# A change to a kernel

A Trainium2 kernel in raw Bass. Each change is traced through the code before it is run; then its result is given, and at the end why.

## The inputs

From the reference program:

~~~python
kernel_name = 'mk_xattn_seq_d4_seqx_r4_c09a52'
~~~

The reference program's inputs, by name, type and shape:

~~~text
x: float32 [8, 112, 256]
ctx_1024: float32 [8, 375, 256]
mask_Bx1xSxS2_ff0: float32 [8, 1, 112, 375]
L0_xattn_sa_ln_g: float32 [256]
L0_xattn_sa_ln_b: float32 [256]
L0_xattn_sa_in_w: float32 [768, 256]
L0_xattn_sa_in_b: float32 [768]
L0_xattn_sa_out_w: float32 [256, 256]
L0_xattn_sa_out_b: float32 [256]
L0_xattn_ca_q_ln_g: float32 [256]
L0_xattn_ca_q_ln_b: float32 [256]
L0_xattn_ca_kv_ln_g: float32 [256]
L0_xattn_ca_kv_ln_b: float32 [256]
L0_xattn_ca_in_w: float32 [768, 256]
L0_xattn_ca_in_b: float32 [768]
L0_xattn_ca_out_w: float32 [256, 256]
L0_xattn_ca_out_b: float32 [256]
L0_xattn_moe_ln_g: float32 [256]
L0_xattn_moe_ln_b: float32 [256]
L0_xattn_router_w: float32 [8, 256]
L0_xattn_router_b: float32 [8]
L0_xattn_e_fc1_w: float32 [8, 1024, 256]
L0_xattn_e_fc1_b: float32 [8, 1024]
L0_xattn_e_fc2_w: float32 [8, 256, 1024]
L0_xattn_e_fc2_b: float32 [8, 256]
L1_xattn_ln1a_g: float32 [256]
L1_xattn_ln1a_b: float32 [256]
L1_xattn_ln1b_g: float32 [256]
L1_xattn_ln1b_b: float32 [256]
L1_xattn_ln2a_g: float32 [256]
L1_xattn_ln2a_b: float32 [256]
L1_xattn_ln2b_g: float32 [256]
L1_xattn_ln2b_b: float32 [256]
L1_xattn_sa_qw: float32 [256, 256]
L1_xattn_sa_qb: float32 [256]
L1_xattn_sa_kw: float32 [256, 256]
L1_xattn_sa_kb: float32 [256]
L1_xattn_sa_vw: float32 [256, 256]
L1_xattn_sa_vb: float32 [256]
L1_xattn_sa_pw: float32 [256, 256]
L1_xattn_sa_pb: float32 [256]
L1_xattn_ca_qw: float32 [256, 256]
L1_xattn_ca_qb: float32 [256]
L1_xattn_ca_kw: float32 [256, 256]
L1_xattn_ca_kb: float32 [256]
L1_xattn_ca_vw: float32 [256, 256]
L1_xattn_ca_vb: float32 [256]
L1_xattn_ca_pw: float32 [256, 256]
L1_xattn_ca_pb: float32 [256]
L1_xattn_m1_w1: float32 [256, 1024]
L1_xattn_m1_b1: float32 [1024]
L1_xattn_m1_w2: float32 [1024, 256]
L1_xattn_m1_b2: float32 [256]
L1_xattn_m2_w1: float32 [256, 1024]
L1_xattn_m2_b1: float32 [1024]
L1_xattn_m2_w2: float32 [1024, 256]
L1_xattn_m2_b2: float32 [256]
L2_xattn_s1: float32 [256]
L2_xattn_wq_c: float32 [256, 16, 64]
L2_xattn_wk_c: float32 [256, 4, 64]
L2_xattn_wv_c: float32 [256, 4, 64]
L2_xattn_wo_c: float32 [1024, 256]
L2_xattn_s2: float32 [256]
L2_xattn_w1_1: float32 [256, 2048]
L2_xattn_w2_1: float32 [1024, 256]
L2_xattn_s3: float32 [256]
L2_xattn_wq_s: float32 [256, 16, 64]
L2_xattn_wk_s: float32 [256, 4, 64]
L2_xattn_wv_s: float32 [256, 4, 64]
L2_xattn_wo_s: float32 [1024, 256]
L2_xattn_s4: float32 [256]
L2_xattn_w1_2: float32 [256, 2048]
L2_xattn_w2_2: float32 [1024, 256]
L3_xattn_ln1_w: float32 [256]
L3_xattn_ln2_w: float32 [256]
L3_xattn_Wq: float32 [256, 1024]
L3_xattn_Wk: float32 [256, 256]
L3_xattn_Wv: float32 [256, 256]
L3_xattn_Wo: float32 [1024, 256]
L3_xattn_Wgate: float32 [256, 1024]
L3_xattn_Wup: float32 [256, 1024]
L3_xattn_Wdown: float32 [1024, 256]
~~~

## The kernel

This version passes the check below. Parts that the changes do not touch are left out, as marked.

~~~python
from contextlib import ExitStack
import numpy as np
import concourse.bass as bass
from concourse import mybir
F32 = mybir.dt.float32
I32 = mybir.dt.int32
F32R = mybir.dt.float32r
ALU = mybir.AluOpType
ACT = mybir.ActivationFunctionType
AX_X = mybir.AxisListType.X
P = 128
B, S, D = 8, 112, 256
# ... lines 13 to 85 left out
        self.nprobs = 8 if self.pairs and dh == 16 else 4
        self.out_at = D if self.out_bank == 6 else 0
        self.pieces = [x for s in sorted(self.plan) for x in self.plan[s]]
        self.bank_of = {x: i % len(self.w_banks) for i, x in enumerate(self.pieces)}
        self.early = [x for s in sorted(self.plan) if s < self.out_step for x in self.plan[s]]
    def bank_at(self, s):
        return (s % 3 if s < 14 else 2 * s - 28) if self.s_banks == 3 else s % self.s_banks
    def in_bank(self, bank, before=None):
        end = len(self.pieces) if before is None else self.pieces.index(before)
        return sum(self.bank_of[x] == bank for x in self.pieces[:end])
class Mlp:
    def __init__(self, name, kind, eps, act, out_bias=None, experts=1):
        self.name, self.kind, self.eps, self.act, self.out_bias, self.experts = name, kind, eps, act, out_bias, experts
BLOCKS = [
    Attn("L0_sa", 16, False, "ln", 1e-5, qkv_bias=True, out_bias=0, reads_ctx=True),
    Attn("L0_ca", 16, True, "ln", 1e-5, norm_ctx=True, qkv_bias=True, out_bias=1),
    Mlp("L0_moe", "ln", 1e-5, "gelu", experts=E),
    Attn("L1_sa", 16, False, "ln", 1e-6, mask="causal", qkv_bias=True, out_bias=2),
    Mlp("L1_m1", "ln", 1e-6, "gelu", out_bias=True),
    Attn("L1_ca", 16, True, "ln", 1e-6, qkv_bias=True, out_bias=3),
    Mlp("L1_m2", "ln", 1e-6, "gelu", out_bias=True),
    Attn("L2_ca", 64, True, "rms", 1e-6, qk="norm"),
    Mlp("L2_m1", "rms", 1e-6, "swiglu"),
    Attn("L2_sa", 64, False, "rms", 1e-6, qk="norm"),
    Mlp("L2_m2", "rms", 1e-6, "swiglu"),
    Attn("L3_ca", 64, True, "rms", 1e-6, norm_ctx=True, mask="input", qk="rope"),
    Mlp("L3_m", "rms", 1e-6, "silu"),
]
NROWS = 4
class Batch:
    def __init__(self, i, o):
        self.i, self.o = i, o
    def __add__(self, k):
        return Batch(self.i, self.o + k)
def parity(m):
    return (m if isinstance(m, int) else m.o) % 2
def pair(m):
    return m // 2 if isinstance(m, int) else m.i + m.o // 2
def starts():
    at = dict(ws=0, hs=0, spread=0, w=0, w0=0, w1=0, w2=0, w3=0, turn=0, pair=0, out=0, xn=0, cn=0, unit=0, masked=0, group=0, o=0, qk=0, ctx=0, mask=0, ff=0, silu=0, clip=0, xt=0, hh=0, wat=0, wml=0)
    rows = []
    for blk in BLOCKS:
        rows.append(dict(at))
        if isinstance(blk, Attn):
            at["w"] += B * len(blk.pieces)
            for w in range(4):
                at[f"w{w}"] += B * blk.in_bank(w)
            at["out"] += B
            at["xn"] += B
            at["cn"] += B * blk.norm_ctx
            at["unit"] += B * blk.units
            at["turn"] += B * blk.units * (not blk.keys_first)
            at["spread"] += B * 2 * (blk.dh == 16 and blk.cross)
            at["pair"] += B * 2 * blk.keys_first
            at["masked"] += B * blk.units * (blk.mask == "causal")
            at["group"] += B * H // HG // blk.wg
            at["o"] += B * blk.no
            at["qk"] += B * bool(blk.qk)
            at["ctx"] += B // 2 * (blk.cross and not blk.ahead or blk.reads_ctx)
            at["mask"] += B // 2 * (blk.mask == "input")
            at["wat"] += 1
        else:
            at["xn"] += B // 2
            at["out"] += B
            if blk.experts > 1:
                at["hh"] += 4
                continue
            at["ws"] += FC
            at["hs"] += B // 2
            at["ff"] += 2 * FC
            at["silu"] += 2 * FC * (blk.act == "silu")
            at["clip"] += 2 * FC * (blk.act == "swiglu")
            at["xt"] += 2
            at["hh"] += 4
            at["wml"] += 1
    rows.append(at)
    return rows
START = starts()
# ... lines 164 to 169 stand in the diff
    at, n = {}, 0
    def put(name, width):
        nonlocal n
        at[name] = n
        n += width
    for blk in BLOCKS:
        put(blk.name + "_g", DC)
        if blk.kind == "ln":
            put(blk.name + "_b", DC)
        if isinstance(blk, Attn):
            if blk.norm_ctx:
                put(blk.name + "_cg", DC)
                if blk.kind == "ln":
                    put(blk.name + "_cb", DC)
            if blk.qkv_bias:
                for x in "qkv":
                    put(blk.name + "_b" + x, DC)
        elif blk.act == "gelu" and blk.experts == 1:
            put(blk.name + "_b1", FC)
            put(blk.name + "_b2", DC)
    put("mask16", 8)
    put("mask16of64", 4)
    put("mask64", 2)
    put("ident", P)
    put("causal", S)
    put("cosq", 64)
    put("sinq", 64)
    put("cosk", KC * 64)
    put("sink", KC * 64)
    put("earlier", E * E)
    put("upper", S)
    put("ones", S)
    put("fulls", B * S // P)
    put("tiles", NT)
    put("rw", DC * E)
    return at, n
COL, NCOL = columns()
def attn_width(blk):
    return DC * blk.cq * P + 2 * DC * D + blk.cq * D
def mlp_width(blk):
    return DC * FF * (1 if blk.act == "gelu" else 2) + FC * D + (FC if blk.experts > 1 else 0)
def build(nc, x, ctx, mask, consts, rows, b2, rbias, rows_hbm, results_hbm, keys_hbm, values_hbm, attn_w, mlp_w, out):
    with ExitStack() as es:
        def sb(name, shape, dt=F32):
            return es.enter_context(nc.sbuf_tensor(name, shape, dt))
        def sem(name):
            return es.enter_context(nc.semaphore(name))
        X = sb("X", [S, B, D])
        cst = sb("cst", [P, NCOL])
        bias_rows = sb("bias_rows", [P, NROWS, D])
        rb_row = sb("rb_row", [P, B * E])
        craw = sb("craw", [KP, 2, KC, D])
        mask_sb = sb("mask_sb", [S, 2, T])
        xn = sb("xn", [S, D])
        qs = sb("qs", [P, DC, S])
        wat = sb("wat", [P, 5 * FF])
        wml = sb("wml", [P, 8 * FF + 2 * FC])
        vz = sb("vz", [P, 2, KC * H * 32])
        stat = sb("stat", [KP, KC * B, 6])
        ctx_mean, ctx_var = sb("ctx_mean", [KP, KC * B])[:, :], sb("ctx_var", [KP, KC * B])[:, :]
        ctx_rstd = {kind: sb("ctx_rstd_" + kind, [KP, KC * B])[:, :] for kind in ("ln", "rms")}
        var = sb("var", [P, 32])
        rstd = sb("rstd", [P, 32])
        newton = sb("newton", [P, 32])
        negmax = sb("negmax", [S, H])
        rowsum = sb("rowsum", [S, H])
        rinv = sb("rinv", [S, H])
        scratch = sb("scratch", [S, FF])
        xo = scratch[:, 2 * D:4 * D].rearrange("p (t d) -> p t d", t=2)
        sizes = dict(qz=2 * H * S, kT=2 * DC * T, pT=4 * KC * HG * S, probs=6 * 448, ms=2 * 448, oT=8 * S,
                     cn=KC * D, hT=DC * S, cT=DC * T, qt=FF, kt=KC * D, sq=FF)
        arena = sb("arena", [P, sum(sizes.values())])
        view, a0 = {}, 0
        for k, n in sizes.items():
            view[k] = arena[:, a0:a0 + n]
            a0 += n
        qz = view["qz"].rearrange("p (t h s) -> p t h s", t=2, h=H)
        kT = view["kT"].rearrange("p (t c k) -> p t c k", t=2, c=DC)
# ... lines 248 to 267 left out
        xT = in_arena(DC * B * S).rearrange("p (c n) -> p c n", c=DC)
# ... lines 269 to 284 left out
        before = in_arena(E * E, S).rearrange("p (i j) -> p i j", i=E)
# ... lines 286 to 309 left out
        ps = es.enter_context(nc.psum_tensor("ps", [P, 8, 512], F32))
# ... lines 311 to 315 left out
        ident = cs("ident", P)
# ... lines 317 to 325 left out
        out_full, out_done = sem("out_full"), sem("out_done")
# ... lines 327 to 369 left out
        last = None
# ... lines 371 to 472 left out
        def _(sp):
            def load_attn(n):
# ... lines 475 to 477 left out
                if i >= back:
                    sp.wait_ge(out_done, START[ATTN[i - back] + 1]["out"])
                sp.dma_start(wat[:, o:o + attn_width(blk)], attn_w[n]).then_inc(wat_loaded[i % 2], 16)
            def load_mlp(n):
                blk, half = BLOCKS[n], wml_half(n)
                i = MLPS.index(n)
                if i:
                    sp.wait_ge(out_done, START[MLPS[i - 1] + 1]["out"])
                sp.dma_start(wml[:, WH * half:WH * half + mlp_width(blk)], mlp_w[n]).then_inc(wml_loaded[half], 16)
            def load_context(n):
# ... lines 488 to 500 left out
                if PREV_CROSS.get(n) is not None:
                    sp.wait_ge(out_done, START[PREV_CROSS[n] + 1]["out"])
# ... lines 503 to 521 left out
            sp.dma_start(X[:, :, :], x.rearrange("b s d -> s b d")).then_inc(loaded, 16)
# ... lines 523 to 532 left out
            def load_tiles(n):
# ... lines 534 to 549 left out
                sp.wait_ge(out_done, START[n]["out"])
# ... lines 551 to 580 left out
            sp.wait_ge(out_done, START[-1]["out"])
            sp.dma_start(out.rearrange("b s d -> s b d"), X[:, :, :]).then_inc(stored, 16)
# ... lines 583 to 585 left out
        def _(pe):
            def attention(n):
# ... lines 588 to 591 left out
                def piece(m, name, outs_before):
# ... lines 593 to 596 left out
                    if outs_before is not None and blk.w_banks[blk.bank_of[name]] == blk.out_bank:
                        wait(pe, out_done, outs_before)
# ... lines 599 to 602 left out
                    if name == "XT":
                        pe.wait_ge(xn_ready, count(st["xn"], 1, m, 1))
                        for c in range(DC):
                            last = nc.tensor.transpose(ps[:, W_BANK, c * S:(c + 1) * S], xn[:, c * P:(c + 1) * P],
                                                       ident[0:S, 0:S])
                    elif name in ("CT0", "CT1"):
# ... lines 609 to 613 left out
                        for q in range(KC):
                            src = cn[0:KP, q] if blk.norm_ctx else craw[:, par, q]
                            last = nc.tensor.transpose(ps[:, W_BANK, q * KP:(q + 1) * KP], src[:, c * P:(c + 1) * P],
                                                       ident[0:KP, 0:KP])
# ... lines 618 to 642 left out
                    elif name in ("QT0", "QT1"):
# ... lines 644 to 646 left out
                        for r in range(4):
                            last = nc.tensor.transpose(ps[:, W_BANK, r * S:(r + 1) * S],
                                                       qt[0:S, (4 * i + r) * P:(4 * i + r + 1) * P], ident[0:S, 0:S])
                    elif name in ("KT0", "KT1"):
# ... lines 651 to 653 left out
                        for q in range(blk.kc):
                            last = nc.tensor.transpose(ps[:, W_BANK, q * blk.kp:(q + 1) * blk.kp],
                                                       kt[0:blk.kp, q, c * P:(c + 1) * P], ident[0:blk.kp, 0:blk.kp])
# ... lines 657 to 698 left out
                def turn(b, s):
# ... lines 700 to 702 left out
                    for i in range(blk.heads):
                        for q in range(blk.kc):
                            o = (i * blk.kc + q) * S
                            last = nc.tensor.transpose(ps[0:blk.kp, T_BANK + s % blk.t_banks, o:o + S],
                                                       buf[:, i * blk.nk + q * blk.kp:i * blk.nk + (q + 1) * blk.kp],
                                                       ident[0:S, 0:S])
                    last.then_inc(transposed, 1)
                def weigh(b, g):
# ... lines 711 to 717 left out
                    if g == blk.wg - 1:
                        wait(pe, o_done, count(st["o"], blk.no, b))
                        if blk.out_bank == O_BANK:
                            wait(pe, out_done, count(st["out"], 1, b))
# ... lines 722 to 756 left out
                for k, name in enumerate(blk.pieces):
                    if blk.w_banks[blk.bank_of[name]] < T_BANK and not waited:
                        wait(pe, out_done, st["out"])
                        waited = True
                    piece(0, name, None)
                if not waited:
                    wait(pe, out_done, st["out"])
# ... lines 764 to 779 left out
                        if not blk.keys_first and s == blk.out_step and b != 0:
                            project(b + -1, min(b + 1, B) if isinstance(b, int) else b + 1)
                        if more(b):
                            for name in blk.plan.get(s, []):
                                piece(b + 1, name, count(st["out"], 1, b) if name not in blk.early else None)
                batches(pe, body)
            def turn_tokens(n, b2_):
                pe.wait_ge(xn_ready, START[n]["xn"] + b2_ + 1)
                if b2_ >= SOON:
                    wait(pe, out_done, START[n]["out"])
                for c in range(DC):
                    for j in range(2):
                        last = nc.tensor.transpose(ps[:, token_bank(b2_), (c * 2 + j) * S:(c * 2 + j + 1) * S],
                                                   xnA[:, 2 * b2_ + j, c * P:(c + 1) * P], ident[0:S, 0:S])
                last.then_inc(h_full, 1)
            def feed_forward(n):
                blk, st = BLOCKS[n], START[n]
                mm = nc.tensor.matmul
                glu = blk.act != "gelu"
                def hidden(out, f, v, half):
                    whi, wlo = chunk_parts(f, 2 if glu else 1)
                    tokens = slice(half * HALF, (half + 1) * HALF)
                    for k2 in range(DC):
                        for i, (w, h) in enumerate(((wlo, 0), (whi, 0), (whi, 1))):
                            last = mm(out, w[:, k2, v], h_split_sb[:, h, k2, tokens], start=k2 == 0 and i == 0,
                                      stop=k2 == DC - 1 and i == 2)
                    return last
                def up(t):
                    f, half = UNITS[t]
                    unit = st["ff"] + t
                    if half == 0:
                        pe.wait_ge(w1_split, st["ws"] + f + 1)
                    if f == 0:
                        pe.wait_ge(h_split, st["hs"] + 2 * (half + 1))
                    if t == 1 and glu:
                        pe.wait_ge(h_done, st["hh"] + SOON)
                        if BLOCKS[n - 1].out_bank < T_BANK:
                            pe.wait_ge(out_done, st["out"])
                    if glu:
                        if t >= 2 and blk.act == "silu":
                            pe.wait_ge(f_read, st["silu"] + t - 1)
                        elif t >= 2:
                            pe.wait_ge(f_min, st["clip"] + t - 1)
                            pe.wait_ge(f_lin, st["clip"] + t - 1)
                        for v in range(2):
                            last = hidden(ps[:, 2 * (t % 2) + v, 0:HALF], f, v, half)
                    else:
                        if t >= 4:
                            pe.wait_ge(f_act, unit - 3)
                        last = hidden(ps[:, t % 4, 0:HALF], f, 0, half)
                    last.then_inc(f_full, 1)
                def down(t):
                    f, half = UNITS[t]
                    unit = st["ff"] + t
                    pe.wait_ge(g_split, unit + 1)
                    if half == 0:
                        pe.wait_ge(w2_split, st["ws"] + f + 1)
                    whi, wlo = down_parts(f)
                    for c in range(DC):
                        for i, (w, g) in enumerate(((wlo, 0), (whi, 0), (whi, 1))):
                            last = mm(ACC(c, half), w[:, c * P:(c + 1) * P], g_split_sb[:, t % 2, g],
                                      start=f == 0 and i == 0, stop=f == FC - 1 and i == 2)
                    last.then_inc(g_used, 1)
                for t in range(2 * FC + 2):
                    if t == 2:
                        for b2_ in range(SOON, B // 2):
                            turn_tokens(n, b2_)
                    if t < 2 * FC:
                        up(t)
                    if t >= 2:
                        down(t - 2)
                for b in range(B):
                    if b % 4 == 0:
                        half = b // 4
                        pe.wait_ge(xt_act, st["xt"] + half + 1)
                        pe.wait_ge(xt_dve, st["xt"] + half + 1)
                        if half == 0:
# ... lines 857 to 866 stand in the diff
                mm = nc.tensor.matmul
                for j, name in enumerate(AHEAD_NAMES):
                    k = NAHEAD * m + j
                    bank = AHEAD_BANKS[k % 3]
                    wait(pe, ahead_done, k - 2)
                    if name == "CT0":
                        pe.wait_ge(ahead_loaded[m % 2], 16 * (m // 2 + 1))
                    if name == "K0":
                        pe.wait_ge(ahead_done, NAHEAD * m + 2)
                    c = int(name[-1])
                    if name[0] == "C":
                        for q in range(KC):
                            last = nc.tensor.transpose(ps[:, bank, q * KP:(q + 1) * KP], craw[:, m % 2, q, c * P:(c + 1) * P], ident[0:KP, 0:KP])
                    elif name[0] == "K":
                        for k2 in range(DC):
                            last = mm(ps[:, bank, 0:T], wk[:, k2, c * P:(c + 1) * P], cT_ahead[:, k2], start=k2 == 0, stop=k2 == DC - 1)
                    else:
                        for i, q in enumerate([0, 1] if c == 0 else [2]):
                            for k2 in range(DC):
                                last = mm(ps[0:KP, bank, i * D:(i + 1) * D], cT_ahead[:, k2, q * KP:(q + 1) * KP], wv[:, k2],
                                          start=k2 == 0, stop=k2 == DC - 1)
                    last.then_inc(ahead_full, 1)
            def mixture(n):
                st = START[n]
                mm = nc.tensor.matmul
                for b2_ in range(B // 2):
                    pe.wait_ge(xn_ready, st["xn"] + b2_ + 1)
                    if b2_ == B // 2 - 1:
                        wait(pe, out_done, st["out"])
                    for c in range(DC):
                        for j in range(2):
                            last = nc.tensor.transpose(ps[:, T_BANK + b2_, (c * 2 + j) * S:(c * 2 + j + 1) * S],
                                                       xnA[:, 2 * b2_ + j, c * P:(c + 1) * P], ident[0:S, 0:S])
                    last.then_inc(h_full, 1)
                rw = cs("rw", DC * E).rearrange("p (k e) -> p k e", k=DC)
                for b in range(B):
                    if b % 2 == 0:
                        pe.wait_ge(h_done, st["hh"] + b // 2 + 1)
                    for k2 in range(DC):
                        last = mm(ps[0:S, 3, b * E:(b + 1) * E], hA[:, k2, b * S:(b + 1) * S], rw[:, k2],
                                  start=k2 == 0, stop=k2 == DC - 1)
                last.then_inc(gate_full, 1)
                pe.wait_ge(wat_loaded[START[AHEAD_AT]["wat"] % 2], 16 * (START[AHEAD_AT]["wat"] // 2 + 1))
                context_ahead(0)
                pe.wait_ge(flagged, 1)
                mm(ps[0:S, 2, 0:E], cs("upper", S, S), counts, start=True, stop=True)
                mm(ps[0:S, 1, 0:E], cs("ones", S, S), counts, start=True, stop=True).then_inc(placed, 1)
                for m in range(1, 4):
                    context_ahead(m)
                pe.wait_ge(gate_ready, 1)
                for b in range(B):
                    last = nc.tensor.transpose(ps[0:E, 4 + b // 4, (b % 4) * S:(b % 4 + 1) * S], gates[:, :, b], ident[0:S, 0:S])
                last.then_inc(gt_full, 1)
                def turn_tile(t):
                    pe.wait_ge(rows_in[t % 2], 16 * (t // 2 + 1))
                    if t >= 2:
                        pe.wait_ge(tile_kept, t - 1)
                    for c in range(DC):
                        last = nc.tensor.transpose(ps[:, 6 + t % 2, c * P:(c + 1) * P], tile_rows[:, t % 2, c * P:(c + 1) * P], ident)
                    last.then_inc(tile_turned, 1)
                def tile_hidden(t):
                    w1 = expert_weights(t)[0]
                    pe.wait_ge(w1_in[t % 2], 16 * (t // 2 + 1))
                    pe.wait_ge(tile_kept, t + 1)
                    for f in range(FC):
                        if t >= 2 and f % 4 == 0:
                            pe.wait_ge(tile_act, 2 * (t - 2) + f // 4 + 1)
                        for k2 in range(DC):
                            last = mm(ps[:, 2 * (t % 2) + f // 4, f % 4 * P:(f % 4 + 1) * P], w1[:, k2, f * P:(f + 1) * P],
                                      tile_hT[:, t % 2, k2], start=k2 == 0, stop=k2 == DC - 1)
                        if f % 4 == 3:
                            last.then_inc(tile_up, 1)
                def tile_results(t):
                    w2 = expert_weights(t)[2]
                    pe.wait_ge(w2_in[t % 2], 16 * (t // 2 + 1))
                    pe.wait_ge(tile_act, 2 * (t + 1))
                    if t >= 2:
# ... lines 944 to 981 left out
        def _(act):
# ... lines 983 to 1101 left out
            def feed_forward(n):
# ... lines 1103 to 1148 left out
                for half in range(2):
                    act.wait_ge(g_used, st["ff"] + 2 * FC - 1 + half)
                    dst = xT[:, 0, half * HALF:(half + 1) * HALF]
# ... lines 1152 to 1212 left out
        def _(dve):
# ... lines 1214 to 1255 left out
            def statistics(link, n, b0, b1):
                if n == len(BLOCKS):
                    return
                blk = BLOCKS[n]
                dve.wait_ge(taken, B * n + b1)
                for b in range(b0, b1):
                    last = v.bn_aggr(mv8[0:S, b], stat8[0:S, b])
                link(last)
                if blk.kind == "rms":
                    link(v.tensor_tensor(newton[0:S, b0:b1], mv8[0:S, b0:b1, 0], mv8[0:S, b0:b1, 0], ALU.mult))
                    link(v.scalar_tensor_tensor(var[0:S, b0:b1], mv8[0:S, b0:b1, 1], blk.eps, newton[0:S, b0:b1], ALU.add, ALU.add))
                else:
                    link(v.tensor_scalar(var[0:S, b0:b1], mv8[0:S, b0:b1, 1], blk.eps, None, ALU.add))
                rsqrt(link, rstd8, S, b1, b0)
            def normalise_tokens(n, p0, p1):
                blk = BLOCKS[n]
                for b in range(2 * p0, 2 * p1):
                    last = normalise(xnA[:, b], X[:, b], blk.kind, rstd8[:, b:b + 1], mv8[0:S, b, 0:1])
# ... lines 1274 to 1283 left out
            def attention(n):
# ... lines 1285 to 1288 left out
                def xs(m):
                    return X[:, m] if isinstance(m, int) else X[:, bass.ds(m.i * 2 + m.o, 1)].rearrange("p o d -> p (o d)")
# ... lines 1291 to 1357 left out
                                last = v.tensor_tensor(k4[:, q], k4[:, q], cos.broadcast_to([KP, 4, 64]), ALU.mult)
                        if name == "kr3":
                            v.tensor_tensor(kt[0:KP], kt[0:KP], sq[0:KP, 0:KC * D].rearrange("p (k d) -> p k d", d=D), ALU.add)\
                                .then_inc(kr_ready, 1)
                        else:
                            link(last)
                def maxima(b, s):
                    par, half = parity(b), pair(b)
                    dve.wait_ge(scored, count(st["unit"], units, b, s + 1))
                    src = ps[0:S, blk.bank_at(s), 0:blk.heads * nk].rearrange("p (h k) -> p h k", k=nk)
                    if blk.mask == "input":
                        if s == 0:
                            dve.wait_ge(mask_loaded[par], half * 16 + 16)
                        at = lagged(b, s, 2, units)
                        if at:
                            reciprocals(*at)
                        v.tensor_tensor_reduce(ms[0:S, s % 2, 0:nk], ps[0:S, blk.bank_at(s), 0:nk], mask_sb[:, par], -1.0, 3.4028234e38,
                                               ALU.add, ALU.min, negmax[:, s:s + 1]).then_inc(maxed, 1)
                        return
                    if blk.mask:
                        wait(dve, exped, count(st["unit"], units, b, s - 1))
                        add = cs("causal", S, S).unsqueeze(1).broadcast_to([S, HG, S])
                        dst = ms[0:S, s % 2, 0:blk.heads * nk].rearrange("p (h k) -> p h k", k=nk)
                        v.tensor_tensor(dst, src, add, ALU.add).then_inc(masked, 1)
                        dve.wait_ge(masked, count(st["masked"], units, b, s + 1))
                        src = dst
                    v.tensor_reduce(negmax[:, s * blk.heads:(s + 1) * blk.heads], src, AX_X, ALU.max, negate=True).then_inc(maxed, 1)
                def reciprocals(b, s):
                    dve.wait_ge(exped, count(st["unit"], units, b, s + 1))
                    us = slice(s * blk.heads, (s + 1) * blk.heads)
                    v.reciprocal(rinv[:, us], rowsum[:, us]).then_inc(recipd, 1)
                def copy_turned(b, s):
                    dve.wait_ge(transposed, count(st["turn"], units, b, s + 1))
                    g = s // gu
                    wait(dve, av_done, count(st["group"], 4 // blk.wg, b, g - 3 if blk.wg == 1 else g // 2 - 1))
                    T_ = ps[0:kp, T_BANK + s % blk.t_banks]
                    if blk.cross:
                        last = v.tensor_copy(pT[0:kp, place(blk, s) // gu % 4, :, place(blk, s) % HG], T_[:, 0:KC * S].rearrange("p (k s) -> p k s", s=S))
                    else:
                        last = v.tensor_copy(pT[0:kp, g % 4, 0], T_[:, 0:HG * S].rearrange("p (h s) -> p h s", s=S))
                    last.then_inc(turned, 1)
                def add_chunks(b, s):
                    g, q = group_of(blk, s)
                    if q == 0:
                        return
                    dve.wait_ge(exped, count(st["unit"], units, b, s + 1))
                    new = pT[0:kp, g, q].rearrange("p h s -> p (h s)")
                    if q == 1:
                        v.tensor_tensor(psums[0:kp, g], pT[0:kp, g, 0].rearrange("p h s -> p (h s)"), new, ALU.add)\
                            .then_inc(part_summed, 1)
                    else:
                        dve.wait_ge(part_summed, count(0, 4, b, g + 1))
                        v.tensor_tensor(psums[0:kp, g], psums[0:kp, g], new, ALU.add).then_inc(summed, 1)
                def divide(b, p):
                    dve.wait_ge(av_done, count(st["group"], 2, b, p + 1))
                    v.reciprocal(inverse, ps[:, L_BANK, 0:HG * S]).then_inc(inverted, 1)
                    dve.wait_ge(inverted, count(st["pair"], 2, b, p + 1))
                    v.tensor_tensor(oT[:, 4 * p:4 * p + 4], ps[:, O_BANK, 0:HG * S].rearrange("p (r s) -> p r s", s=S),
                                    inverse.rearrange("p (r s) -> p r s", s=S), ALU.mult).then_inc(o_done, 1)
                def update(b):
                    dve.wait_ge(out_full, count(st["out"], 1, b, 1))
                    W = ps[0:S, blk.out_bank, blk.out_at:blk.out_at + D]
                    if blk.out_bias is not None:
                        links[0](v.tensor_tensor(xo[:, 0], W, bias_rows[0:S, blk.out_bias], ALU.add))
                        v.tensor_tensor(xs(b), xo[:, 0], xs(b), ALU.add).then_inc(out_done, 1)
                    else:
                        v.tensor_tensor(xs(b), W, xs(b), ALU.add).then_inc(out_done, 1)
                def take_updated(b):
                    if n + 1 < len(BLOCKS):
                        dve.wait_ge(out_done, count(st["out"], 1, b, 1))
                        take(b, xs(b))
                start = chain[0]
                behind = n > 0 and isinstance(BLOCKS[n - 1], Mlp) and BLOCKS[n - 1].experts == 1
                link = Links(start)
                for s in range(units):
                    for name in blk.dve.get(s, []):
                        if name != "norm" or not behind:
                            extra(name, 0, link)
# ... lines 1436 to 1442 stand in the diff
                def body(b):
                    if b == 0:
                        link = Links(start + c0)
                    elif b == B:
                        link = Links(start + B * c0 + (B - 1) * cu + context.k + after[0])
                    else:
                        link = Links(count(start + c0 - cu, c0 + cu, b))
                    links[0] = link
                    if blk.reads_ctx and b == B - 1:
                        dve.wait_ge(ctx_read, B)
                        context_statistics(context)
                        link = links[0] = Links(context.base + context.k)
                    for s in steps(b, blk, blk.out_step + 1):
                        if s == 0 and more(b) and blk.keys_first:
                            extra("norm", b + 1, link)
                        if b != B and not blk.keys_first:
                            maxima(b, s)
                        at = lagged(b, s, 1, units)
                        if blk.mask == "input" and b == B and s < 2:
                            reciprocals(*lagged(b, s, 2, units))
                        elif at and not blk.keys_first:
                            if blk.mask != "input":
                                reciprocals(*at)
                        elif at and blk.kc > 1:
                            add_chunks(*at)
                        if b == B and feeds(n) and s == 0 and blk.keys_first:
                            dve.wait_ge(scored, START[n + 1]["unit"])
                            normalise_tokens(n + 1, 0, SOON)
                        at = lagged(b, s, lag, units)
                        if at and not blk.keys_first:
                            copy_turned(*at)
                        if b == B and feeds(n) and s == 0 and not blk.keys_first:
                            dve.wait_ge(scored, START[n + 1]["unit"])
                            normalise_tokens(n + 1, 0, SOON)
                        if s == blk.out_step and b == B and feeds(n):
                            soon = Links(links[0].base + links[0].k)
                            split_tokens(soon, n + 1, 0, SOON)
                            links[0] = link = Links(soon.base + soon.k)
                            after[0] += soon.k
                        if s == blk.out_step and b != 0:
                            update(b + -1)
                            if b == B - 1 or b == B:
                                take_updated(b + -1)
                                tail = Links(links[0].base + links[0].k)
                                statistics(tail, n + 1, 0 if b == B - 1 else B - 1, b)
                                after[0] += tail.k
                        if more(b):
                            for name in blk.dve.get(s, []):
                                if name != "norm" or not blk.keys_first:
                                    extra(name, b + 1, link)
                        if s == blk.out_step and more(b) and b != 0:
                            take_updated(b + -1)
                        if at and blk.keys_first and at[1] % (2 * gu) == 2 * gu - 1:
                            divide(at[0], at[1] // (2 * gu))
                    if b == B:
                        chain[0] = start + B * (c0 + cu) + context.k + after[0]
                batches(dve, body)
            def feed_forward(n):
                blk, st = BLOCKS[n], START[n]
                link = Links(chain[0])
                normalise_tokens(n, SOON, B // 2)
                split_tokens(link, n, SOON, B // 2)
                def split_hidden(t, unit):
                    if blk.act == "swiglu":
                        dve.wait_ge(g_rounded, st["clip"] + t + 1)
                    else:
                        if unit - st["ff"] >= 2:
                            dve.wait_ge(g_used, unit - 1)
                        link(v.tensor_copy(g_split_sb[:, t % 2, 0], g32[:, t % 2]))
                    v.tensor_tensor(g_split_sb[:, t % 2, 1], g32[:, t % 2], g_split_sb[:, t % 2, 0].bitcast(F32), ALU.subtract)\
                        .then_inc(g_split, 1)
                for t in range(2 * FC):
                    unit = st["ff"] + t
                    if blk.act == "gelu":
                        dve.wait_ge(f_act, unit + 1)
                    elif blk.act == "silu":
                        dve.wait_ge(f_act, unit + 1)
                        v.tensor_tensor(g32[:, t % 2], ps[:, 2 * (t % 2) + 1, 0:HALF], ta[:, t % 2], ALU.mult).then_inc(f_read, 1)
                        dve.wait_ge(f_read, st["silu"] + t + 1)
                    else:
                        dve.wait_ge(f_full, unit + 1)
                        v.tensor_scalar(ta[:, t % 2], ps[:, 2 * (t % 2), 0:HALF], 7.0, None, ALU.min).then_inc(f_min, 1)
                        dve.wait_ge(f_lin, st["clip"] + t + 1)
                        link(v.tensor_scalar(tc[:, t % 2], tc[:, t % 2], -6.0, 8.0, ALU.max, ALU.min))
                        link(v.tensor_tensor(tc[:, t % 2], tc[:, t % 2], ta[:, t % 2], ALU.mult))
                        if t:
                            split_hidden(t - 1, unit - 1)
                        dve.wait_ge(f_act, unit + 1)
                        v.tensor_tensor(g32[:, t % 2], tc[:, t % 2], tb[:, t % 2], ALU.mult).then_inc(g_made, 1)
                    if blk.act != "swiglu" or t == 2 * FC - 1:
                        split_hidden(t, unit)
                for half in range(2):
                    dve.wait_ge(g_used, st["ff"] + 2 * FC - 1 + half)
                    dst = xT[:, 1, half * HALF:(half + 1) * HALF]
                    if blk.out_bias:
                        last = v.tensor_scalar(dst, ACC(1, half), cs(blk.name + "_b2", DC)[:, 1:2], None, ALU.add)
                    else:
                        last = v.tensor_copy(dst, ACC(1, half))
# ... lines 1541 to 1552 stand in the diff
                blk, st = BLOCKS[n], START[n]
                link = Links(chain[0])
                for b in range(B):
                    last = normalise(xnA[:, b], X[:, b], blk.kind, rstd8[:, b:b + 1], mv8[0:S, b, 0:1])
                    if b % 2 == 1:
                        last.then_inc(xn_ready, 1)
                dve.wait_ge(gate_full, 1)
                link(v.tensor_tensor(logits, ps[0:S, 3, 0:B * E].rearrange("p (b e) -> p b e", b=B),
                                     rb_row[0:S].rearrange("p (b e) -> p b e", b=B), ALU.add))
                link(v.tensor_reduce(lmax, logits, AX_X, ALU.max))
                v.tensor_tensor(picked, logits, lmax.unsqueeze(2).broadcast_to([S, B, E]), ALU.subtract).then_inc(gate_exp, 1)
                for b in range(B):
                    lj = logits[:, b].unsqueeze(1).broadcast_to([S, E, E])
                    li = logits[:, b].unsqueeze(2).broadcast_to([S, E, E])
                    v.tensor_tensor(big1[:, b], lj, li, ALU.is_gt)
                    last = v.tensor_tensor(big2[:, b], lj, li, ALU.is_equal)
                link(last)
                early = cs("earlier", E * E, S).rearrange("p (i j) -> p i j", i=E)
                link(v.tensor_tensor(big2, big2, early.unsqueeze(1).broadcast_to([S, B, E, E]), ALU.mult))
                link(v.tensor_tensor(big1, big1, big2, ALU.add))
                link(v.tensor_reduce(rank, big1, AX_X, ALU.add))
                link(v.tensor_scalar(flags, rank, float(TOP), None, ALU.is_lt))
                by_expert = flags.rearrange("p b e -> p e b")
                v.tensor_reduce(counts, by_expert, AX_X, ALU.add).then_inc(flagged, 1)
                for b in range(B):
                    last = v.tensor_tensor(big1[:, b], by_expert, early[:, b].unsqueeze(1).broadcast_to([S, E, B]), ALU.mult)
                link(last)
                link(v.tensor_reduce(within, big1, AX_X, ALU.add))
                dve.wait_ge(gate_exp, 2)
                link(v.scalar_tensor_tensor(lexp, rank, float(TOP), lexp, ALU.is_lt, ALU.mult))
                link(v.tensor_reduce(gsum, lexp, AX_X, ALU.add))
                link(v.reciprocal(grec, gsum))
                dve.wait_ge(placed, 1)
                totals = ps[0:S, 1, 0:E].unsqueeze(2).broadcast_to([S, E, B * S // P])
                link(v.tensor_tensor(over, totals, cs("fulls", B * S // P, S).unsqueeze(1).broadcast_to([S, E, B * S // P]), ALU.is_gt))
                link(v.tensor_reduce(ntiles, over, AX_X, ALU.add))
                link(v.tensor_tensor(before, ntiles.unsqueeze(1).broadcast_to([S, E, E]), early, ALU.mult))
                link(v.tensor_reduce(tile0, before, AX_X, ALU.add))
                link(v.scalar_tensor_tensor(slots, tile0.unsqueeze(1).broadcast_to([S, B, E]), float(P),
                                            ps[0:S, 2, 0:E].unsqueeze(1).broadcast_to([S, B, E]), ALU.mult, ALU.add))
                link(v.tensor_tensor(slots, slots, within, ALU.add))
                for k in range(TOP):
                    link(v.scalar_tensor_tensor(picked, rank, float(k), slots, ALU.is_equal, ALU.mult))
                    link(v.tensor_reduce(slot32[:, k], picked, AX_X, ALU.add))
                    v.tensor_copy(slot[:, k], slot32[:, k]).then_inc(slot_ready, 1)
                link(v.tensor_tensor(until, tile0, ntiles, ALU.add))
                link(v.tensor_tensor(behind, until[0:1].unsqueeze(1).broadcast_to([1, NT, E]),
                                     cs("tiles", NT, 1).unsqueeze(2).broadcast_to([1, NT, E]), ALU.is_le))
                link(v.tensor_reduce(expert32, behind, AX_X, ALU.add))
                v.tensor_scalar(expert, expert32, float(E - 1), None, ALU.min).then_inc(experts_known, 1)
                by_token = gates[:, :, :].rearrange("p e b -> p b e")
                v.tensor_tensor(by_token, lexp, grec.unsqueeze(2).broadcast_to([S, B, E]), ALU.mult).then_inc(gate_ready, 1)
                dve.wait_ge(gate_ready, 1)
                for k in range(TOP):
                    link(v.scalar_tensor_tensor(picked, rank, float(k), by_token, ALU.is_equal, ALU.mult))
                    link(v.tensor_reduce(gate[:, k], picked, AX_X, ALU.add))
                def keep_tile(t):
                    dve.wait_ge(tile_turned, t + 1)
                    if t >= 2:
                        dve.wait_ge(tile_up, 2 * (t - 1))
                    for c in range(DC):
                        last = v.tensor_scalar(tile_hT[:, t % 2, c], ps[:, 6 + t % 2, c * P:(c + 1) * P], cs(blk.name + "_g", DC)[:, c:c + 1],
                                               cs(blk.name + "_b", DC)[:, c:c + 1], ALU.mult, ALU.add)
                    last.then_inc(tile_kept, 1)
                def add_bias(b, bank):
                    v.tensor_tensor(X[:, b], ps[0:S, bank, D:2 * D], X[:, b], ALU.add).then_inc(bias_added, 1)
                keep_tile(0)
                keep_tile(1)
                for t in range(NT):
                    if t + 2 < NT:
                        keep_tile(t + 2)
                    dve.wait_ge(tile_down, t + 1)
                    if t >= 2:
                        dve.wait_ge(tile_stored[t % 2], 16 * (t // 2))
                    v.tensor_copy(tile_out[:, t % 2], ps[:, 4 + t % 2, 0:D]).then_inc(tile_out_kept, 1)
                    if 2 <= t < 2 + B:
                        add_bias(t - 2, 4 + t % 2)
                dve.wait_ge(bias_added, B)
                for b in range(B):
                    dve.wait_ge(gathered[b], 16 * TOP)
                    link(v.scalar_tensor_tensor(X[:, b], results[:, b, 0], gate[:, 0, b:b + 1], X[:, b], ALU.mult, ALU.add))
                    v.scalar_tensor_tensor(X[:, b], results[:, b, 1], gate[:, 1, b:b + 1], X[:, b], ALU.mult, ALU.add).then_inc(out_done, 1)
                    dve.wait_ge(out_done, st["out"] + b + 1)
                    take(b, X[:, b])
                    if b == B - 2:
                        statistics(link, n + 1, 0, B - 1)
                statistics(link, n + 1, B - 1, B)
# ... lines 1640 to 1644 left out
            for b in range(B):
                take(b, X[:, b])
            first = Links(chain[0])
            statistics(first, 0, 0, B)
            chain[0] += first.k
            for n, blk in enumerate(BLOCKS):
                wait(dve, out_done, START[n]["out"])
# ... lines 1652 to 1752 left out
def kernel(**inputs):
# ... lines 1754 to 1783 left out
    put("ident", np.eye(P, dtype=np.float32))
# ... lines 1785 to 1793 left out
    put("earlier", np.tile((np.arange(E)[None] < np.arange(E)[:, None]).astype(np.float32).reshape(1, -1), (P, 1)))
# ... lines 1795 to 1838 left out
~~~

## The check

Each version is built for the chip and then run in the instruction-level simulator with its race detector on. The run must end, and the outputs must be finite and agree with the reference within bounds. A version can fail by a data race, a semaphore race, a deadlock, NaN or inf, wrong values, a read of memory that it has not written, or a refusal by the build. The simulator fills memory that was never written with NaN and refuses most reads of bytes that still belong to an earlier tile.

## Change 1, to the kernel above

~~~diff
--- before.py
+++ after.py
@@ -164,6 +164,7 @@
 UNITS = [(f, h) for f in range(FC) for h in range(2)]
 UNITS[1], UNITS[2] = UNITS[2], UNITS[1]
 SOON = 3
+RESULT_BANK = (0, 1, 2, 3, 4, 6, 0, 1)
 def feeds(n):
     return n + 1 < len(BLOCKS) and isinstance(BLOCKS[n + 1], Mlp) and BLOCKS[n + 1].experts == 1
 def columns():
@@ -857,10 +858,10 @@
                             pe.wait_ge(f_act, st["ff"] + 2 * FC)
                             if blk.act == "silu":
                                 pe.wait_ge(f_read, st["silu"] + 2 * FC)
-                        else:
-                            pe.wait_ge(out_done, st["out"] + 4)
+                    if b >= 6:
+                        pe.wait_ge(out_done, st["out"] + b - 5)
                     for c in range(DC):
-                        last = nc.tensor.transpose(ps[0:S, b % 4, c * P:(c + 1) * P], xT[:, c, b * S:(b + 1) * S], ident)
+                        last = nc.tensor.transpose(ps[0:S, RESULT_BANK[b], c * P:(c + 1) * P], xT[:, c, b * S:(b + 1) * S], ident)
                     last.then_inc(out_full, 1)
             def context_ahead(m):
                 _, wk, wv, _ = attn_weights(AHEAD_AT)
@@ -1436,7 +1437,7 @@
                 c0 = link.k
                 if behind:
                     late = Links(start + c0)
-                    statistics(late, n, B // 2, B)
+                    statistics(late, n, 2, B)
                     start += late.k
                 cu = int(blk.out_bias is not None)
                 context = Links(start + B * c0 + (B - 2) * cu)
@@ -1541,12 +1542,12 @@
                     last.then_inc(xt_dve, 1)
                 for b in range(B):
                     dve.wait_ge(out_full, st["out"] + b + 1)
-                    v.tensor_tensor(X[:, b], ps[0:S, b % 4, 0:D], X[:, b], ALU.add).then_inc(out_done, 1)
+                    v.tensor_tensor(X[:, b], ps[0:S, RESULT_BANK[b], 0:D], X[:, b], ALU.add).then_inc(out_done, 1)
                     if n + 1 < len(BLOCKS):
                         dve.wait_ge(out_done, st["out"] + b + 1)
                         take(b, X[:, b])
-                    if b == B // 2 - 1 and n + 1 < len(BLOCKS):
-                        statistics(link, n + 1, 0, B // 2)
+                    if b == 1 and n + 1 < len(BLOCKS):
+                        statistics(link, n + 1, 0, 2)
                         normalise(xn[:, :], X[:, 0], BLOCKS[n + 1].kind, rstd8[:, 0:1], mv8[0:S, 0, 0:1]).then_inc(xn_ready, 1)
                 chain[0] += link.k
             def mixture(n):
~~~

### Trace

1. The diff by hunk:
 - Hunk 1 adds the constant `RESULT_BANK = (0, 1, 2, 3, 4, 6, 0, 1)`.
 - Hunk 2 (PE, end of `feed_forward`) moves the result transposes from bank `b % 4` to `RESULT_BANK[b]`. It drops the wait `out_done >= st["out"] + 4` at b = 4 and adds `out_done >= st["out"] + b - 5` for b >= 6.
 - Hunk 3 (DVE, `attention` start) changes the late statistics from batches 4..7 to 2..7. This touches `mv8`, `var`, `newton`, `rstd8`, `taken` and the link chain.
 - Hunk 4 (DVE, end of `feed_forward`) reads `RESULT_BANK[b]` and computes statistics 0..1 after b = 1 instead of 0..3 after b = 3. The `xn` normalise and its `xn_ready` increment move earlier.

2. The constant has eight entries for b = 0..7, and both users index it with a Python `range(B)`. Bank numbers are below 8. Each result takes 256 fp32 columns, 1 KiB, within one 2 KiB bank. Producer and consumer use the same table, so the value for batch b is read where it was written.

3. PE first half, b = 0..3. Banks 0..3 held hidden outputs. The retained waits under `if half == 0` are `f_act >= st["ff"] + 2 * FC` and, for silu, `f_read`. For gelu the ACT read, in the left-out lines, is the only read of these banks. For swiglu, `f_act` for unit t follows the ACT work, while DVE reads the bank with `f_min`. Are all swiglu readers complete? PE executes `down(2*FC-1)` before this loop, which waits `g_split >= unit + 1`. That split follows `g_made`, computed from `ta` and `tc`, hence after the min and linear reads. Every old reader is ordered.

4. PE b = 4. The enclosing `if b % 4 == 0` still waits `xt_act >= st["xt"] + 2` and `xt_dve >= st["xt"] + 2`. Bank 4 may be one of the ACC banks, and the definition of `ACC` is left out. ACT copies c = 0 and DVE copies c = 1 for half 0 and half 1, with two counts each per block (`at["xt"] += 2`). At value +2 both engines have read both halves. Whichever bank ACC(c, half) uses, its accumulator has been evacuated before bank 4 is overwritten, and the same waits stand before bank 6 at b = 5. Every ACC matmul precedes on PE, and the Trainium skill's PSUM page states that matmuls complete in program order.

5. Does the removed `+4` wait protect anything else? It guarded reuse of banks 0..3 at b = 4..7. Now b = 4 uses bank 4 and b = 5 uses bank 6, neither holding an unread result. At b = 6, bank 0 needs result 0 read: the wait is `st["out"] + 1`, and `out_done` +1 is attached to the add for b = 0. At b = 7, bank 1 needs result 1 read: the wait is `st["out"] + 2`. Only DVE increments `out_done`, once per batch and in order. Both reuses close on the exact count.

6. Is there a PSUM collision between neighbouring transposes and DVE reads? While DVE reads bank 0 for b = 0, PE may run to b = 5 through banks 1, 2, 3, 4 and 6. It stops at b = 6 until bank 0 is read. With result 0 read and result 1 in progress, PE writes bank 0 and DVE reads bank 1. No pair shares a bank. The two transposes into one bank (c = 0, 1) do not accumulate, so clearing `has_written` bits is harmless.

7. Next question: does the following attention write bank 4 or 6 before DVE has read results 4 and 5? Its batch 0 loop says `if blk.w_banks[blk.bank_of[name]] < T_BANK and not waited: wait(pe, out_done, st["out"])`. Pieces in banks at or above T_BANK before the first low-bank piece do not wait. From `mixture`, `T_BANK + b2_` with b2_ up to 3 sits beside gate bank 3 and must end by bank 7, which is consistent with T_BANK = 4. So an early piece such as XT, released by `xn_ready`, could run while results 4 and 5 are unread.

8. This matters only if such a piece uses bank 4 or 6. The tuples `w_banks` and the values of `W_BANK`, `O_BANK` and `L_BANK` are left out. What is printed: transposed probabilities start at `T_BANK + s % blk.t_banks`, so bank 4 serves turning in the blocks that are not keys_first. Averages use `O_BANK`, with bank 6 singled out by `out_at = D if self.out_bank == 6`. Turning, weighing and projecting come after `if not waited: wait(pe, out_done, st["out"])`. The table skips 5 and 7. No printed line puts an early piece in bank 4 or 6, so the point stays an open risk without a shown fault.

9. Other early PE users: `turn_tokens` belongs to an MLP following attention, and `context_ahead` runs only in the mixture. Neither directly follows a `feed_forward`, since every such block is followed by attention or is last.

10. DVE b = 1, hunk 4. `take` has run for b = 0 and 1, each after waiting `out_done`. `statistics(link, n + 1, 0, 2)` waits `taken >= B * (n + 1) + 2`. Block 0 uses base 0 with eight initial takes, so each block's takes are offset by B and the count is exact. The body writes `mv8` and `var` columns 0..1, then `rsqrt` with bounds 2 and 0. The printed steps are linked. `normalise` reads `rstd8[:, 0:1]` and `mv8[0:S, 0, 0:1]`, both covered by range 0..1.

11. Does the early write to `xn` overrun a reader? Its last readers are the XT transposes of the preceding attention. DVE has since waited `out_full` for results PE issued much later, and PE work completes in order. `xn_ready` still gets one increment here, after the B//2 of this MLP, matching `at["xn"] += B // 2`.

12. Late statistics: `statistics(late, n, 2, B)` waits `taken >= B * n + 8` and fills columns 2..7. Together with 0..1 all eight are covered. Is column 2 or 3 read first? Before this call only batch 0 extras run, without norm when `behind`. Later batches are normalised in `body`, after the late call. `behind` is true exactly after a non-expert MLP, where the early part ran; the mixture keeps its own 0..7 coverage.

13. Do chain totals move? The printed link calls in `statistics` are one per operation, whatever b0:b1 is. The inside of `rsqrt` is left out, but widths 4 and 4 become 2 and 6, and each caller uses its own `link.k`: `chain[0] += link.k` and `start += late.k`. Counts are measured, not assumed.

14. Deadlock: PE at b = 6 needs DVE's add for b = 0, which needs only `out_full` for b = 0. PE at b = 7 needs the add for b = 1, which DVE issues before the statistics. The statistics wait on `taken` and the chain, and no printed line makes them wait on PE. The final MLP skips statistics through `n + 1 < len(BLOCKS)`. No cycle appears.

15. Weighing: bank reuse, `xn_ready`, statistics coverage and chain counts all close. The riskiest new access is the transpose into banks 4 and 6. Its accumulator readers are closed by the `xt_act` and `xt_dve` waits at half 1. Later users are closed by the `out_done` wait of the next attention, except for possible early pieces in undisplayed banks. If that exception were real, it would be a PE/DVE race on a bank. The printed lines show none, so the forecast is a pass.

Verdict before the run: it passes the check (chance of passing: 82 in 100).

### Result

The version passed the check.

## Why change 1 passed

A near version failed with a data race:

~~~text
PsumBankConflict: PSUM bank conflict (core 0): DVE READ(ps) and the earlier PE WRITE(ps) both use PSUM bank 0, partitions 0-31, and nothing orders them: the earlier instruction is PE instruction #3016 and engine DVE is only synchronized with PE instructions through #3014.
Prior Instruction I-3758 :  PE Matmult out=[dt.float32@ps_set+384:[[4096, 112], [1, 128]]] in=[dt.float32@cst_set+104:[[1188, 128], [1, 128]], dt.float32@arena_set+5744:[[19498, 128], [1, 112]]] start_tensor_calc=True stop_tensor_calc=True is_transpose=True tile_size=(128, 128) tile_position=(0, 0)  update:S[out_full]++1
[cut]
~~~

From that version to this one:

~~~diff
--- before.py
+++ after.py
@@ -165,4 +165,5 @@
 UNITS[1], UNITS[2] = UNITS[2], UNITS[1]
 SOON = 3
+RESULT_BANK = (0, 1, 2, 3, 4, 6, 0, 1)
 def feeds(n):
     return n + 1 < len(BLOCKS) and isinstance(BLOCKS[n + 1], Mlp) and BLOCKS[n + 1].experts == 1
@@ -858,7 +859,8 @@
                             if blk.act == "silu":
                                 pe.wait_ge(f_read, st["silu"] + 2 * FC)
-                    o = b % 2 * D
+                    if b >= 6:
+                        pe.wait_ge(out_done, st["out"] + b - 5)
                     for c in range(DC):
-                        last = nc.tensor.transpose(ps[0:S, b // 2, o + c * P:o + (c + 1) * P], xT[:, c, b * S:(b + 1) * S], ident)
+                        last = nc.tensor.transpose(ps[0:S, RESULT_BANK[b], c * P:(c + 1) * P], xT[:, c, b * S:(b + 1) * S], ident)
                     last.then_inc(out_full, 1)
             def context_ahead(m):
@@ -1436,5 +1438,5 @@
                 if behind:
                     late = Links(start + c0)
-                    statistics(late, n, 1, B)
+                    statistics(late, n, 2, B)
                     start += late.k
                 cu = int(blk.out_bias is not None)
@@ -1541,10 +1543,10 @@
                 for b in range(B):
                     dve.wait_ge(out_full, st["out"] + b + 1)
-                    v.tensor_tensor(X[:, b], ps[0:S, b // 2, b % 2 * D:(b % 2 + 1) * D], X[:, b], ALU.add).then_inc(out_done, 1)
+                    v.tensor_tensor(X[:, b], ps[0:S, RESULT_BANK[b], 0:D], X[:, b], ALU.add).then_inc(out_done, 1)
                     if n + 1 < len(BLOCKS):
                         dve.wait_ge(out_done, st["out"] + b + 1)
                         take(b, X[:, b])
-                    if b == 0 and n + 1 < len(BLOCKS):
-                        statistics(link, n + 1, 0, 1)
+                    if b == 1 and n + 1 < len(BLOCKS):
+                        statistics(link, n + 1, 0, 2)
                         normalise(xn[:, :], X[:, 0], BLOCKS[n + 1].kind, rstd8[:, 0:1], mv8[0:S, 0, 0:1]).then_inc(xn_ready, 1)
                 chain[0] += link.k
~~~

The pass holds because unread results never share a bank with a transpose that PE may issue. `RESULT_BANK = (0, 1, 2, 3, 4, 6, 0, 1)` gives batches 0 to 5 six different banks. Before banks 0 and 1 return at b = 6 and 7, `pe.wait_ge(out_done, st["out"] + b - 5)` demands counts +1 and +2, which the adds that read results 0 and 1 post. The accumulators are protected by the `xt_act` and `xt_dve` waits at b = 4.

The near version wrote bank `b // 2` at offset `b % 2 * D`, so batches 0 and 1 shared bank 0 in disjoint columns. Its message names a PE write at `ps_set+384`: 256 + 128, which is b = 1, c = 1. DVE is synchronized only through #3014, while that write is #3016. With two transposes per batch, #3014 is likely the last of batch 0 and the reader likely the batch 0 add. `out_full` for batch 0 released DVE while nothing held back PE's batch 1.

The deciding rule is in the message and in the Trainium skill's PSUM page: two engines must not be in one bank and 32-partition quadrant at once, even at different columns. On the chip that pairing raises `PSUM_COLLISION`; this kernel was not run there.

The trace in hindsight. The forecast was right. Steps 5 and 6 decided it: waits of +1 and +2 before banks 0 and 1 return, and no bank shared between the result being read and the one being written.

Step 13 is false where it says the link calls are "one per operation". For batches 0..1 there are two `bn_aggr` calls and for 2..7 six, each group with one `link(last)`. The number of links is still independent of the range, so its conclusion stands.

Steps 7 and 8 rested on the left-out `w_banks` and bank constants, and step 13 on the left-out `rsqrt`. Step 4 holds whichever banks the left-out `ACC` names. The passing run settles for the checker the doubt about early attention pieces meeting results 4 and 5; the chip was not run.

To carry over. When PE results are repacked into PSUM banks, list for each bank which result DVE may still be reading while PE writes the next, and count the wait that precedes each reuse. Disjoint columns of one bank and quadrant do not separate two engines.
